# A change to a kernel

A Trainium2 kernel in raw Bass. Each change is traced through the code before it is run; then its result is given, and at the end why.

## The inputs

The reference program's inputs, by name, type and shape:

~~~text
L0_attn_x: float32 [1, 2048, 128]
L0_attn_Wq: float32 [128, 128]
L0_attn_bq: float32 [128]
L0_attn_Wk: float32 [128, 128]
L0_attn_bk: float32 [128]
L0_attn_Wv: float32 [128, 128]
L0_attn_bv: float32 [128]
L0_attn_Wo: float32 [128, 128]
L0_attn_bo: float32 [128]
L0_ffn_router_w: float32 [16, 128]
L0_ffn_gate_up_proj: float32 [16, 128, 256]
L0_ffn_down_proj: float32 [16, 128, 128]
L0_ffn_shared_gate_w: float32 [512, 128]
L0_ffn_shared_up_w: float32 [512, 128]
L0_ffn_shared_down_w: float32 [128, 512]
L0_c: float32 [1, 128]
L0_wmod: float32 [128, 768]
L1_attn_Wk: float32 [128, 16]
L1_attn_Wv: float32 [128, 16]
L1_attn_Wq: float32 [8, 128, 16]
L1_attn_Wp: float32 [128, 128]
L1_attn_bp: float32 [128]
L1_ffn_W_r: float32 [128, 128]
L1_ffn_W_k: float32 [128, 128]
L1_ffn_W_v: float32 [128, 128]
L1_ffn_mu_r: float32 [128]
L1_ffn_mu_k: float32 [128]
L1_c: float32 [1, 128]
L1_wmod: float32 [128, 768]
~~~

## The kernel

This version passes the check below. Parts that the changes do not touch are left out, as marked.

~~~python
import concourse.bass as bass
from concourse import mybir
from contextlib import ExitStack
F32 = mybir.dt.float32
BF16 = mybir.dt.bfloat16
U32 = mybir.dt.uint32
I32 = mybir.dt.int32
ALU = mybir.AluOpType
ACT = mybir.ActivationFunctionType
AX = mybir.AxisListType
S = 2048
CH = 512
EPS = 1e-5
NEG = -1e30
LEAD = {(L, u): 5 if L == 0 or u == 7 else 4 if u > 4 else 3 for L, n in ((0, 16), (1, 8)) for u in range(n)}
MOST = (3, 5)
LAG = 1
STORED = (16 * 7, 16 * 5)
LOADED = {"k": 96, "q": 192, "k1": 48, "q1": 96}
PARTS = {("k", c): 2 for c in range(4)} | {("q", 0): 2}
PICKED = (("k", 0), ("q", 0))
PART_OF = {"k": (0, 1, 2, 0, 1, 0), "q": (0, 0, 0, 1, 1, 2)}
GROUPS = ((0, 12, 0, 28), (12, 16, 28, 20))
NT = 48
SLOTS = (16, 8)
UNITS = ([(c, q) for c in range(4) for q in range(4)], [(c, q) for c in range(4) for q in range(2)])
DCOLS = (8, 16)
QUADS = (4, 2)
STEPS0 = 256
PO = {n: i + 1 for i, n in enumerate(("ones", "k1", "mh", "id0", "id", "h0", "va", "idb", "mq0", "mq",
                                      "it0", "it1", "ub0", "xp0", "ub"))}
SCALED = {n: i + 1 for i, n in enumerate(("wo", "bo", "bp", "wp", "wvv", "dn"))}
def kts(L, u):
    return 16 if L == 0 else 4 * (UNITS[1][u][0] + 1)
def first_col(L, u, kt):
    return 0 if L == 0 else max(0, 128 * (kt - 4 * UNITS[1][u][0]))
def score_tiles(L, u):
    if L == 0:
        pairs = [(qt, kb) for kb in range(4) for qt in range(4)] if u == 0 else [(qt, kb) for qt in range(4) for kb in range(4)]
        return [(qt, pair, kb) for qt, kb in pairs for pair in range(2)]
    return [(qt, pair, kb) for qt in range(4) for kb in range(UNITS[1][u][0] + 1) for pair in range(2)]
class Plan:
    def __init__(self):
        self.order, self.turn, self.used, self.over, self.full, self.fills = [], {}, {}, {}, {}, {}
        self.slot, self.split_eng, self.xh_prev, self.pv = {}, {}, {}, {}
        self.wide, self.masks = set(), {}
        self.xb = self.pvs = self.s_next = self.t_next = self.tails = 0
        self.xh_key = [None, None]
        self.n_eng = {"dv": 0, "po": 0}
        self.gate = {}
    def stage(self, *a):
        self.order.append(a)
    def take(self, key, bank, over=(), filled=True):
        n = self.used.get(bank, 0)
        self.used[bank] = n + 1
        if filled:
            self.full[key] = self.fills[bank] = self.fills.get(bank, 0) + 1
        self.turn[key] = (bank, n)
        if over:
            self.over[key] = [(b, self.used.get(b, 0)) for b in over]
    def next_t(self):
        self.t_next += 1
        return f"T{(self.t_next - 1) % 3}"
    def norm(self, st, c):
        if st in (0, 3):
            self.xh_prev[st, c] = self.xh_key[c % 2]
        self.stage("norm", st, c)
    def turn_h(self, st, c, bank, over=()):
        self.take(("turn", st, c), bank, over)
        if st in (0, 3):
            self.xh_key[c % 2] = ("turn", st, c)
        self.stage("turn", st, c)
    def project(self, kind, c, bank, half=None):
        self.slot[kind, c] = len(self.slot)
        self.take((kind, c), bank)
        self.stage("project", kind, c, half)
    def split(self, kind, c, eng):
        self.n_eng[eng] += 1
        self.split_eng[kind, c] = (eng, self.n_eng[eng])
        self.stage("split", kind, c)
def make_plan():
    P = Plan()
    loads = []
    def load_slabs():
        while loads:
            kind, c = loads.pop(0)
            if (kind, c) not in PICKED:
                P.stage("load", kind, c, 0)
    def load_rest(*chunks):
        for kind, c in chunks:
            P.stage("load", kind, c, 1)
    def project(kind, c, bank):
        P.project(kind, c, bank)
    def split(kind, c, eng):
        P.split(kind, c, eng)
        loads.append((kind, c))
    later, after, light = {}, {}, {}
    ready = {}
    def at(step, *fns, book=later):
        for fn in fns:
            book.setdefault(step, []).append(fn)
    def at_side(step, *fns):
        at(step, *fns, book=light)
    def beside(key, *a):
        P.take((key,) + a, P.next_t())
        P.stage(key, *a)
    def next_s():
        P.s_next += 1
        return f"S{(P.s_next - 1) % 2}"
    def between(key, *a):
        b = next_s()
        P.take((key,) + a, b, (b + "a", b + "b"))
        if key in ("up", "m1"):
            P.gate[(key,) + a] = len(P.gate) + 1
        P.stage(key, *a)
    def project_q(c, half):
        if half == 0:
            P.project("q", c, P.next_t(), half)
        else:
            P.stage("project", "q", c, half)
            P.split("q", c, "po")
            at_side(16 * c + 2, lambda: P.stage("load", "q", c, 0))
    def scaled_weights():
        beside("bias_v")
        P.stage("scale")
        for c in range(4):
            P.xb += 1
            P.stage("bias0", c)
    def route(s, c, wait=3):
        at_side(s, lambda: P.stage("stats", 1, c))
        at_side(s + 0.5, lambda: P.norm(1, c))
        at(s + wait, lambda: P.turn_h(1, c, P.next_t()))
        at(s + wait + 1, lambda: beside("logits", c))
        at_side(s + wait + 1.5, lambda: P.stage("top", c))
        at_side(s + wait + 2, lambda: P.stage("prep", c))
    def sort(s, g):
        t0, t1 = GROUPS[g][:2]
        at(s, lambda: beside("rank", g))
        for i, t in enumerate((1, 1.5, 2, 2.5, 3, 4)):
            at_side(s + t, lambda i=i: P.stage("place", g, i))
        for k, t in enumerate(range(t0, t1)):
            at_side(s + 3 + k / 2, lambda t=t: P.stage("scatter", g, t))
        for k in range(SLOTS[g]):
            at_side(s + 4.5 + k * (0.5 if g else 0.75), lambda k=k: P.stage("fetch", g, k, P.pvs))
        s += 4 + (t1 - t0) // 2
        at_side(s, lambda: P.stage("sorted", g))
        return s + 2
    def experts(s, g, pace):
        n = GROUPS[g][3] // 2
        def m0(p):
            if p < n:
                beside("m0", g, p)
        def m1(p):
            if 0 <= p < n:
                between("m1", g, p)
        def m2(p):
            if 0 <= p < n:
                beside("m2", g, p)
                for k in (2 * p + SLOTS[g], 2 * p + 1 + SLOTS[g]):
                    if k < GROUPS[g][3]:
                        P.stage("fetch", g, k, P.pvs)
# ... lines 162 to 167 left out
    def shared(s, c, apart):
        for bl in range(4):
            at(s + apart * bl, lambda bl=bl: between("up", c, bl))
        at(s + 4 * apart, lambda: between("down", c))
    def setup1(s, c):
        def accept():
            P.stage("accept", c)
            P.stage("stats", 2, c)
        def turn():
            P.turn_h(2, c, P.next_t())
            P.xb += 1
            P.stage("bias1", c)
        def rows():
            for kind in ("q1", "k1"):
                project(kind, c, P.next_t())
            for kind in ("q1", "k1"):
                split(kind, c, "dv")
            load_slabs()
            ready[c] = now[0] + (4 if c == 3 else 3)
        def values():
            beside("v1", c)
            P.stage("v1_copy", c)
# ... lines 190 to 195 left out
    def mix(s, c):
        def turn():
            P.turn_h(3, c, P.next_t())
            at_side(now[0] + 1, lambda: P.stage("mix_x", c))
            at(now[0] + 2, lambda: beside("mix_k", c), lambda: beside("mix_r", c), book=after)
            at(now[0] + 4, lambda: beside("mix_v", c), book=after)
        at_side(s + 1, lambda: P.stage("stats", 3, c))
        at_side(s + 3, lambda: P.norm(3, c))
        at(s + 5, turn, book=after)
# ... lines 205 to 246 left out
    for kind, pair, bank in (("k", 0, "S0a"), ("q", 0, "S0b"), ("k", 1, "S1b"), ("q", 1, "S1a")):
# ... lines 248 to 252 left out
    for kind, pair in (("k", 0), ("q", 0), ("k", 1), ("q", 1)):
# ... lines 254 to 256 left out
    def values(c):
        P.take(("v", c), ("O", "T2")[c % 2])
        P.stage("values", c)
# ... lines 260 to 274 left out
    def may_begin(L, u):
        return L == 0 or ready.get(UNITS[1][u][0], now[0] + 1) <= now[0]
    def may_score():
        if si[0] >= len(tiles):
            return False
        return may_begin(*tiles[si[0]][:2])
# ... lines 281 to 287 left out
        if si[0] == len(tiles) or tiles[si[0]][:2] != (L, u):
            P.stage("neg", L, u)
            def neg_turn():
                P.take(("neg", L, u), P.next_t())
                P.stage("neg_turn", L, u)
                out[L, u] = 1
            urgent.append((now[0] + 2, neg_turn))
    def tail(d):
        banks = ("O", "T0", "O", "T1", "T0", "O") + ("S0a", "S1a", "T2", "S0b", "S1b", "T0", "T1", "O") * 4
        parts = ("os", "o_turn", "w_turn", "y", "norm", "turn", "mix_x", "mix_k", "mix_r", "mix_v")
        for j in range(4):
            if 0 <= d - j < len(parts):
                part = parts[d - j]
                if part not in ("os", "norm", "mix_x"):
                    b = banks[P.tails]
                    P.take(("tail", part, j), b, (b[:2],) if b[0] == "S" else ())
                    P.tails += 1
                P.stage("tail", part, j)
    def finish(L, u):
        c, quad = UNITS[L][u]
        last = quad == QUADS[L] - 1
        if (L, u) == units[-1]:
            for d in range(3, 13):
                tail(d)
            return
        P.stage("os", L, u)
        def o_turn():
            (between if L == 1 and u < 6 else beside)("o_turn", L, u)
            if last:
                at(now[0] + (2 if u < 15 else 1), w_turn)
        def w_turn():
            beside("w_turn", L, c)
            at(now[0] + 1, y)
        def y():
            P.take(("y", L, c), P.next_t())
            P.stage("y", L, c, P.xb)
            after_chunk(L, c, now[0])
# ... lines 325 to 358 left out
    def do_light(half=0):
        for k in sorted(k for k in light if k <= now[0] + half):
            for fn in light.pop(k):
                fn()
    def do_later():
        if urgent and urgent[0][0] <= now[0]:
            urgent.pop(0)[1]()
            return
        for book in (later, after):
            k = min(book, default=now[0] + 1)
            if k <= now[0]:
                fn = book[k].pop(0)
                if not book[k]:
                    book.pop(k)
                fn()
                return
    def rate(L, J):
        k = 0
        for J2 in range(J, min(J + 24, len(steps))):
            due = sum(n for n, s0, of in zip(many, starts, units) if s0 - LEAD[of] <= J2 and may_begin(*of))
            k = max(k, -(-(due - si[0]) // (J2 - J + 1)))
        return min(k, MOST[L]) if may_score() else 0
# ... lines 381 to 395 left out
        elif i in (5, 7, 9, 11, 13, 15):
# ... lines 397 to 409 left out
        elif i in (25, 27, 29, 31):
# ... lines 411 to 419 left out
        L, u, _ = steps[min(J, len(steps) - 1)]
# ... lines 421 to 460 left out
    def __init__(self, engine, own):
        self.engine, self.own, self.n, self.met = engine, own, 0, {}
    def wait_ge(self, sem, value):
        if self.met.get(sem.name, 0) < value:
            self.engine.wait_ge(sem, value)
            self.met[sem.name] = value
    def tick(self, instruction):
        instruction.then_inc(self.own, 1)
        self.n += 1
    def settle(self):
        self.wait_ge(self.own, self.n)
def adaln_two_layers(nc, A, out):
    ctx = ExitStack()
    P = make_plan()
    order, turn = P.order, P.turn
    with ctx:
        def sb(name, shape, dt=F32):
            return ctx.enter_context(nc.sbuf_tensor(name, shape, dt))
        def pb(name, shape):
            return ctx.enter_context(nc.psum_tensor(name, shape, F32))
        def sem(name):
            return ctx.enter_context(nc.semaphore(name))
# ... lines 483 to 490 left out
        hT = sb("hT", [128, 1 + S])
        xh = sb("xh", [128, 8, 128])
        PT = [sb(f"PT{i}", [128, 1024]) for i in range(4)]
# ... lines 494 to 496 left out
        mv = sb("mv", [128, 16, 2])
        ve = sb("ve", [128, 16])
        rs = sb("rs", [128, 16])
        mh = sb("mh", [128, 4])
# ... lines 501 to 510 left out
        idf = sb("idf", [128, 128])
# ... lines 512 to 518 left out
        XP = sb("XP", [128, 16, 128])
        OH = sb("OH", [128, 16, 16])
# ... lines 521 to 523 left out
        LT = sb("LT", [128, 16, 16])
# ... lines 525 to 528 left out
        idxu = sb("idxu", [128, NT], U32)
        sgT, suT = sb("sgT", [128, CH]), sb("suT", [128, CH])
        sdT = sb("sdT", [128, 4, 128])
        wk1, wv1 = sb("wk1", [128, 16]), sb("wv1", [128, 16])
        wq1 = sb("wq1", [128, 128])
        wp1 = sb("wp1", [128, 128])
        wr, wkk, wvv = (sb(n, [128, 128]) for n in ("wr", "wkk", "wvv"))
        mur, muk, omr, omk = (sb(n, [128, 1]) for n in ("mur", "muk", "omr", "omk"))
        desc = sb("desc", [128, 16])
        cc = sb("cc", [128, 2])
        csg = sb("csg", [128, 2])
        cs = sb("cs", [128, 2])
        mc = sb("mc", [128, 2, 4])
        gB = sb("gB", [128, 4, 128])
        gH = sb("gH", [128, 2, 128])
        rows = sb("rows", [128, 2, 128])
        half_score = sb("half_score", [128, 16])
        kv = sb("kv", [128, 584])
        rk = sb("rk", [128, 208])
# ... lines 548 to 552 left out
        BANK = {r: pb(r, [128, CH])[:, :] for r in ("T0", "T1", "T2", "O")}
# ... lines 554 to 556 left out
        sorted_x = [nc.dram_tensor(f"sorted_x{g}", [GROUPS[g][3] * 128, 128], F32).ap() for g in range(2)]
        sorted_y = [nc.dram_tensor(f"sorted_y{g}", [GROUPS[g][3] * 128, 128], F32).ap() for g in range(2)]
        scratch = {n: nc.dram_tensor(f"rows_{n}", [3, 16 if n == "k1" else 128, S], BF16).ap() for n in ("q", "k", "q1", "k1")}
# ... lines 560 to 565 left out
        XS = Vf[:, 0:3584].rearrange("p (i n) -> p i n", n=128)
# ... lines 567 to 571 left out
        mt = Kf[:, 0:20 * CH].bitcast(F32).rearrange("p (a n) -> p a n", n=CH)
# ... lines 573 to 576 left out
        F_SPLIT = {0: PT[0][:, 0:CH], 1: PT[0][:, CH:], 2: Os[:, 0, :]}
        def split_memory(kind, c):
            n = P.slot[kind, c]
            rows = 16 if kind == "k1" else 128
            if n < 3:
                return n, 0, F_SPLIT[n][0:rows], PT[1 + n][0:rows, 0:768].bitcast(BF16).rearrange("p (s n) -> p s n", s=3)
            first = 3 if n % 2 else 4
            return 3 + n % 2, (n - first) // 2, qf[0:rows, n % 2, :], q3[0:rows, n % 2, :, :]
# ... lines 585 to 587 left out
        po_const, dv_const, late_made = sem("po_const"), sem("dv_const"), sem("late_made")
# ... lines 589 to 593 left out
        ln_stats, ln_scale, ln_normed = ([sem(f"ln_{n}{s}") for s in range(4)] for n in ("stats", "scale", "normed"))
        high_part = sem("high_part")
        low_parts = {"dv": sem("low_parts_dv"), "po": sem("low_parts_po")}
# ... lines 597 to 612 left out
        mix_x_act, mix_xk, mix_xr, mix_kk, mix_out, stored = (
            sem(n) for n in ("mix_x_act", "mix_xk", "mix_xr", "mix_kk", "mix_out", "stored"))
        xd = A["L0_attn_x"].rearrange("a (t p) n -> p (a t) n", p=128)
        off = lambda v: bass.IndirectOffsetOnAxis(ap=v, axis=0)
        def col(v):
            return v.rearrange("(n a) -> n a", a=1)
        def hc(c, a=0, b=CH):
            return hT[:, 1 + CH * c + a:1 + CH * c + b]
        def x_hat(s, t):
            return XP[:, t, :] if s in (1, 2) else xh[:, t % 8, :]
        def four(c):
            return slice(4 * c, 4 * c + 4)
        def global_unit(L, u):
            return u + 16 * L
        def step_no(L, j):
            return j + STEPS0 * L
        def shift_rows(L, u, h4):
            c, quad = UNITS[L][u]
            if L == 0:
                first = 64 * (h4 % 2) + 48
                return Qs[first:first + 3, 2 * quad + h4 // 2, CH * c:CH * c + CH]
            return Q1[96:99, 4 * quad + h4, CH * c:CH * c + CH]
        def tile(v, j):
            return v[:, 128 * j:128 * j + 128]
        def load_q(e, c, par, heads, loaded):
            cols = slice(CH * c, CH * c + CH)
            for j, part in enumerate((0, 0, 0, 1, 1, 2)):
                r0 = 64 * par + 8 * j
                src = scratch["q"][part, :, cols].rearrange("(d two h) n -> two d h n", two=2, h=8)[par]
                e.dma_start(Qs[r0:r0 + 8, heads, cols], src[:, heads, :]).then_inc(loaded, 16)
        def late_loads():
            return ((woT[:, :], A["L0_attn_Wo"]),
                    (boB[:, :], A["L0_attn_bo"].partition_broadcast(128)),
                    (bpB[:, :], A["L1_attn_bp"].partition_broadcast(128)),
                    (rwT[:, :], A["L0_ffn_router_w"]),
                    (sgT[:, :], A["L0_ffn_shared_gate_w"]), (suT[:, :], A["L0_ffn_shared_up_w"]),
                    (sdT[:, :, :], A["L0_ffn_shared_down_w"].rearrange("(b f) h -> f b h", f=128)),
                    (wk1[:, :], A["L1_attn_Wk"]), (wv1[:, :], A["L1_attn_Wv"]),
                    (wq1[:, :], A["L1_attn_Wq"].rearrange("c d q -> c (d q)")),
                    (wp1[:, :], A["L1_attn_Wp"]),
                    (wr[:, :], A["L1_ffn_W_r"]), (wkk[:, :], A["L1_ffn_W_k"]), (wvv[:, :], A["L1_ffn_W_v"]),
                    (mur[:, :], col(A["L1_ffn_mu_r"])), (muk[:, :], col(A["L1_ffn_mu_k"])))
        LD_W1 = 16 * 16
        def w_of(g, k):
            return Wt[g][k % SLOTS[g]]
        def two_before(g, p):
            return (g, p - 2) if p >= 2 else (0, GROUPS[0][3] // 2 - 2 + p) if g else None
        def two_tiles(v):
            return v.rearrange("p (k n) -> p k n", k=2)
        def pe_program(e):
            pe = Program(e, None)
            def opened(key):
                b, n = turn[key]
                pe.wait_ge(bank_free[b], n)
                for other, m in P.over.get(key, ()):
                    pe.wait_ge(bank_free[other], m)
                return BANK[b], bank_full[b]
            def done(key):
                b, n = turn[key]
                pe.wait_ge(bank_free[b], n + 1)
            def rows_in(c, quad, pair, kb):
                for kind, chunk in (("k", kb), ("q", c)):
                    if chunk == 0 and quad == 0:
                        done(("pick", kind, pair))
                    else:
                        pe.wait_ge(rows_loaded[kind, chunk, int(quad > 0 and (kind, chunk) in PARTS)], LOADED[kind])
            for name, *a in order:
# ... lines 680 to 786 left out
                elif name == "neg_turn":
                    L, u = a
                    U = global_unit(L, u)
# ... lines 790 to 796 left out
                elif name == "st":
# ... lines 798 to 805 left out
                    U = global_unit(L, u)
# ... lines 807 to 826 left out
                elif name == "pv":
# ... lines 828 to 833 left out
                    if L == 0:
                        pe.wait_ge(po_const, PO["va"])
                    d1 = DCOLS[L] + 1
                    last = (L, u) == (1, 7) and kt > 12
# ... lines 838 to 876 left out
                elif name == "tail" and ("tail",) + tuple(a) in turn:
# ... lines 878 to 880 left out
                    if part == "o_turn":
                        done(("o_more", j) if j else ("o", 1, 7))
                        e.transpose(out_, tile(Os[:, 1, :], j), idf[:, :]).then_inc(full, 1)
                    elif part == "w_turn":
                        done(("tail", "o_turn", j))
                        e.transpose(out_, vw[:, 1, j, :], idf[:, :]).then_inc(full, 1)
                    elif part == "y":
                        done(("tail", "w_turn", j))
                        e.matmul(out_, tile(vwT[:, 1, :], j), wp1[:, :], start=True, stop=True).then_inc(full, 1)
                    elif part == "turn":
                        pe.wait_ge(ln_normed[3], 3 + j + 1)
                        e.transpose(out_, x_hat(3, 12 + j), idf[:, :]).then_inc(full, 1)
                    elif part == "mix_k":
                        pe.wait_ge(mix_xk, 3 + j + 1)
                        e.matmul(out_, wkk[:, :], tile(mt[:, 6, :], j), start=True, stop=True).then_inc(full, 1)
                    elif part == "mix_r":
                        pe.wait_ge(mix_xr, 3 + j + 1)
                        e.matmul(out_, tile(mt[:, 5, :], j), wr[:, :], start=True, stop=True).then_inc(full, 1)
                    else:
                        pe.wait_ge(mix_kk, 3 + j + 1)
                        e.matmul(out_, tile(mt[:, 7, :], j), wvv[:, :], start=True, stop=True).then_inc(full, 1)
                elif name == "logits":
                    (c,) = a
                    bank, full = opened(("logits", c))
                    done(("turn", 1, c))
                    pe.wait_ge(ld_w1, LD_W1)
# ... lines 907 to 909 left out
                elif name == "up":
# ... lines 911 to 914 left out
                    two = Sb[turn["up", c, bl][0]]
                    e.matmul(two[:, 0, :], sgT[:, 128 * bl:128 * bl + 128], hc(c), start=True, stop=True).then_inc(gate_made, 1)
                    e.matmul(two[:, 1, :], suT[:, 128 * bl:128 * bl + 128], hc(c), start=True, stop=True).then_inc(full, 1)
                elif name == "down":
                    (c,) = a
# ... lines 920 to 928 left out
                elif name == "rank":
# ... lines 930 to 933 left out
                    pe.wait_ge(one_hot, t1 // 4)
                    pe.wait_ge(po_const, PO["ub"])
                    m = e.matmul(bank[:, 0:n], Ub[:, :], OHb[:, t0:t1, :].rearrange("p t n -> p (t n)"), start=True, stop=True)
                    for t in range(t0, t1 - 1):
# ... lines 938 to 990 left out
        def dv_program(e):
            dv = Program(e, dv_own)
            def filled(key):
                b, n = turn[key]
                dv.wait_ge(bank_full[b], P.full[key])
                return BANK[b], bank_free[b]
            def done(key):
                b, n = turn[key]
                dv.wait_ge(bank_free[b], n + 1)
            def passed(key):
                b, n = turn[key]
                dv.wait_ge(bank_full[b], P.full[key])
# ... lines 1003 to 1013 left out
            for name, *a in order:
# ... lines 1015 to 1052 left out
                elif name == "norm":
                    s, c = a
                    if s == 1:
                        if c < 3:
                            continue
                        dv.wait_ge(zero_x, 32)
                    dv.wait_ge(ln_scale[s], c + 1)
                    if P.xh_prev.get((s, c)):
                        passed(P.xh_prev[s, c])
# ... lines 1062 to 1064 left out
                elif name == "split":
                    kind, c = a
                    eng, k = P.split_eng[kind, c]
                    if eng == "dv":
# ... lines 1069 to 1073 left out
                        dv.settle()
                        e.tensor_tensor(parts[:, 2, :], f, parts[:, 1, :], ALU.subtract).then_inc(low_parts["dv"], 1)
                elif name == "pick" and a[0] == "q":
                    kind, pair = a
                    bank, free = filled(("pick", kind, pair))
                    e.tensor_copy(Qs[0:112, pair, 0:CH], bank[0:112, :]).then_inc(free, 1)
                elif name == "tail":
                    part, j = a
                    t = 12 + j
                    if part == "os" and j:
                        dv.wait_ge(pv_done, P.pv["tail", j])
                        if j == 1:
                            done(("o", 1, 7))
# ... lines 1087 to 1099 left out
                    elif part == "y":
# ... lines 1101 to 1103 left out
                        done(("tail", part, j))
                        dv.tick(e.bn_stats(st[:, t, :], xs[:, t, :]))
                        dv.settle()
                        e.bn_aggr(mv[:, t, :], st[:, t, :]).then_inc(ln_stats[3], 1)
                    elif part == "norm":
                        dv.wait_ge(ln_scale[3], 3 + j + 1)
                        if j == 0:
                            passed(("turn", 3, 1))
                        e.tensor_scalar(x_hat(3, t), xs[:, t, :], mv[:, t, 0:1], rs[:, t:t + 1], ALU.subtract, ALU.mult).then_inc(ln_normed[3], 1)
                    elif part == "mix_x":
                        hp = hT[:, CH * 3 + 128 * j:CH * 3 + 128 * j + 128]
                        for i, w, made in ((1, omk, mix_xk), (0, omr, mix_xr)):
                            dv.wait_ge(mix_x_act, 6 + 2 * j + 2 - i)
                            v = tile(mt[:, 5 + i, :], j)
                            e.scalar_tensor_tensor(v, hp, w[:, 0:1], v, ALU.mult, ALU.add).then_inc(made, 1)
                    elif part == "mix_v":
                        bank, free = filled(("tail", part, j))
                        done(("tail", "mix_r", j))
                        v = tile(mt[:, 9, :], j)
                        e.scalar_tensor_tensor(v, tile(mt[:, 8, :], j), 1.0, bank[:, 0:128], ALU.add, ALU.mult).then_inc(free, 1)
                        done(("tail", part, j))
                        e.tensor_tensor(xs[:, t, :], xs[:, t, :], v, ALU.add).then_inc(mix_out, 1)
                elif name == "s":
                    L, u, qt, pair, kb = a
# ... lines 1128 to 1132 left out
                elif name == "neg":
# ... lines 1134 to 1136 left out
                    U = global_unit(L, u)
# ... lines 1138 to 1166 left out
                elif name == "top":
# ... lines 1168 to 1174 left out
                    dv.settle()
                    dv.wait_ge(late_made, 2)
                    dv.tick(e.tensor_tensor(wv_, eq, b4(desc[:, :].unsqueeze(1)), ALU.mult))
                    dv.settle()
# ... lines 1179 to 1292 left out
        def ac_program(e):
            ac = Program(e, None)
            def filled(key):
                b, n = turn[key]
                ac.wait_ge(bank_full[b], P.full[key])
                return BANK[b], bank_free[b]
            def done(key):
                b, n = turn[key]
                ac.wait_ge(bank_free[b], n + 1)
            def passed(key):
                b, n = turn[key]
                ac.wait_ge(bank_full[b], P.full[key])
# ... lines 1305 to 1308 left out
            for name, *a in order:
# ... lines 1310 to 1318 left out
                elif name == "project" and a[2] != 0:
# ... lines 1320 to 1324 left out
                    if kind == "q":
                        ac.wait_ge(bq_scaled, 1)
                        e.activation(f, bank, ACT.Identity, bias=bqs[:, :], scale=8.0 ** -0.5).then_inc(free, 1)
                    elif kind == "k":
                        ac.wait_ge(ld_w0, 64)
                        e.activation(f, bank, ACT.Identity, bias=bk[:, :], scale=1.0).then_inc(free, 1)
                    else:
                        e.activation(f, bank[0:n_rows], ACT.Copy, scale=1.0 if kind == "k1" else 128.0 ** -0.5).then_inc(free, 1)
                    done((kind, c))
                    e.activation(parts[:, 0, :], f, ACT.Copy).then_inc(high_part, 1)
                elif name == "pick" and a[0] == "k":
                    kind, pair = a
                    bank, free = filled(("pick", kind, pair))
                    e.activation(Ks[0:112, pair, 0:CH], bank[0:112, :], ACT.Copy).then_inc(free, 1)
                elif name == "values":
                    (c,) = a
                    bank, free = filled(("v", c))
                    e.activation(Va[:, four(c), :, 0:8], bank.rearrange("p (t h d) -> p t h d", t=4, h=16), ACT.Copy).then_inc(free, 1)
                elif name == "gates":
                    bank, free = filled(("gates",))
                    e.activation(gf, bank, ACT.Copy).then_inc(free, 1)
                elif name == "bias_v":
                    bank, free = filled(("bias_v",))
                    e.activation(bvb[:, :], bank[:, 0:128], ACT.Copy).then_inc(free, 1)
                elif name == "rows":
                    bank, free = filled(("rows",))
                    e.activation(rows[:, 0, :], bank[:, 0:128], ACT.Copy)
                    e.activation(rows[:, 1, :], bank[:, 128:256], ACT.Copy, bias=1.0).then_inc(free, 1)
                elif name == "neg_turn":
                    L, u = a
                    bank, free = filled(("neg", L, u))
                    U = global_unit(L, u)
                    if U >= 2:
                        ac.wait_ge(shift_in[(U - 2) % 4], 64 * ((U - 2) // 4 + 1))
                    e.activation(nrow[:, U % 2, :], bank.bitcast(BF16)[0:12, 0:CH], ACT.Copy).then_inc(free, 1)
                elif name == "st":
                    L, j, u, kt, pair = a
                    J = step_no(L, j)
                    lo = first_col(L, u, kt)
                    if (L, j, pair) in P.wide:
                        _, free = filled(("st", L, j, 2 * pair))
                        ac.wait_ge(pv_done, J - 1)
                        both = PT[(2 * j + pair) % 4][:, :].rearrange("p (i n) -> p i n", i=2)[:, :, lo:CH]
                        e.activation(both, Sb[turn["st", L, j, 2 * pair][0]][:, :, lo:CH], ACT.Exp).then_inc(free, 1)
                        continue
                    for i in range(2):
                        bank, free = filled(("st", L, j, 2 * pair + i))
                        if J >= 2:
                            ac.wait_ge(pv_done, J - 1)
                        e.activation(PT[(2 * j + pair) % 4][:, CH * i + lo:CH * i + CH], bank[:, lo:CH], ACT.Exp).then_inc(free, 1)
                elif name == "tail":
                    part, j = a
                    if part == "os" and j == 0:
                        ac.wait_ge(pv_done, P.pv["tail", 0])
                        passed(("o_turn", 1, 5))
                        e.activation(Os[:, 1, :], Ob, ACT.Copy).then_inc(bank_free["O"], 1)
                    elif part == "w_turn":
                        bank, free = filled(("tail", part, j))
                        passed(("y", 1, 1))
                        e.activation(tile(vwT[:, 1, :], j), bank[:, 0:128], ACT.Copy).then_inc(free, 1)
                    elif part == "turn":
                        bank, free = filled(("tail", part, j))
                        e.activation(hc(3, 128 * j, 128 * j + 128), bank[:, 0:128], ACT.Identity, bias=mc[:, 1, 2:3], scale=mc[:, 1, 3:4]).then_inc(free, 1)
                    elif part == "mix_x":
                        done(("tail", "turn", j))
                        done(("mix_v", 1))
                        ac.wait_ge(mix_out, 2)
                        e.activation(tile(mt[:, 6, :], j), hc(3, 128 * j, 128 * j + 128), ACT.Copy, scale=muk[:, 0:1]).then_inc(mix_x_act, 1)
                        e.activation(tile(mt[:, 5, :], j), hc(3, 128 * j, 128 * j + 128), ACT.Copy, scale=mur[:, 0:1]).then_inc(mix_x_act, 1)
                    elif part == "mix_k":
                        bank, free = filled(("tail", part, j))
                        v = tile(mt[:, 7, :], j)
                        e.activation(v, bank[:, 0:128], ACT.Relu).then_inc(free, 1)
                        done(("tail", part, j))
                        e.activation(v, v, ACT.Square).then_inc(mix_kk, 1)
                    elif part == "mix_r":
                        bank, free = filled(("tail", part, j))
                        e.activation(tile(mt[:, 8, :], j), bank[:, 0:128], ACT.Tanh, scale=0.5).then_inc(free, 1)
                elif name == "os":
                    L, u = a
                    U = global_unit(L, u)
                    ac.wait_ge(pv_done, P.pv[L, u])
                    if U >= 2:
                        passed(("o_turn",) + (((0, U - 2) if U - 2 < 16 else (1, U - 18))))
                    e.activation(Os[:, u % 2, :], Ob, ACT.Copy).then_inc(bank_free["O"], 1)
                elif name == "w_turn":
                    L, c = a
# ... lines 1412 to 1414 left out
                    elif L == 1:
                        passed(("y", 0, c + 2))
                    e.activation(vwT[:, c % 2, :], bank, ACT.Copy).then_inc(free, 1)
                elif name == "o_turn":
                    L, u = a
                    if L == 0:
                        bank, free = filled(("o_turn", L, u))
                        if u >= 2:
                            ac.wait_ge(vw_made, u - 1)
                        e.activation(om[:, u % 2, :, :], bank.rearrange("p (x w) -> p x w", w=32)[:, :, 0:9], ACT.Copy).then_inc(free, 1)
                elif name == "y":
                    L, c, _ = a
                    if L == 0:
                        bank, free = filled(("y", L, c))
                        e.activation(vw[:, c % 2, :, :].rearrange("p q n -> p (q n)"), bank, ACT.Copy).then_inc(free, 1)
                elif name == "logits":
                    (c,) = a
                    bank, free = filled(("logits", c))
                    if c:
                        ac.wait_ge(one_hot, c)
                    e.activation(lg, bank[:, 0:64].rearrange("p (t n) -> p t n", t=4), ACT.Copy).then_inc(free, 1)
                elif name == "prep":
                    (c,) = a
                    ac.wait_ge(one_hot, c + 1)
                    e.activation(half_score[:, four(c)], lm[:, four(c)], ACT.Tanh, scale=0.5).then_inc(score, 1)
                elif name == "rank":
                    (g,) = a
                    bank, free = filled(("rank", g))
                    if g:
                        ac.wait_ge(expert_rows, g)
                    e.activation(rk[:, :], bank[:, 0:208], ACT.Copy).then_inc(free, 1)
                elif name == "up":
                    c, bl = a
                    ac.wait_ge(gate_made, P.gate["up", c, bl])
                    if ups:
                        done(("up",) + ups[-1])
                    ups.append((c, bl))
                    e.activation(bsg, Sb[turn["up", c, bl][0]][:, 0, :], ACT.Tanh, scale=0.5).then_inc(gate_tanh, 1)
                elif name == "m0":
                    g, p = a
                    bank, free = filled(("m0", g, p))
                    if two_before(g, p):
                        passed(("m1",) + two_before(g, p))
                    e.activation(hS[p % 2], bank[:, 0:256], ACT.Copy).then_inc(free, 1)
                elif name == "m1":
                    g, p = a
                    ac.wait_ge(gate_made, P.gate["m1", g, p])
                    if two_before(g, p):
                        done(("m1",) + two_before(g, p))
                    e.activation(tS[p % 2], Sb[turn["m1", g, p][0]][:, 0, 0:256], ACT.Tanh, scale=0.5).then_inc(gate_tanh, 1)
                elif name == "m2":
                    g, p = a
                    bank, free = filled(("m2", g, p))
                    e.activation(XS[:, 2 * p:2 * p + 2, :], two_tiles(bank[:, 0:256]), ACT.Copy, scale=0.5).then_inc(free, 1)
                elif name == "mix_x":
                    (c,) = a
# ... lines 1471 to 1474 left out
                    if c >= 2:
                        done(("mix_v", c - 2))
                        ac.wait_ge(mix_out, c - 1)
                    ac.wait_ge(late_made, 4)
                    ac.wait_ge(po_const, PO["h0"])
                    ac.wait_ge(pv_done, STEPS0)
                    e.activation(mt[:, s + 1, :], hc(c), ACT.Copy, scale=muk[:, 0:1]).then_inc(mix_x_act, 1)
                    e.activation(mt[:, s, :], hc(c), ACT.Copy, scale=mur[:, 0:1]).then_inc(mix_x_act, 1)
                elif name == "mix_k":
                    (c,) = a
                    bank, free = filled(("mix_k", c))
                    e.activation(mt[:, 5 * (c % 2) + 2, :], bank, ACT.Relu).then_inc(free, 1)
                elif name == "mix_r":
                    (c,) = a
                    bank, free = filled(("mix_r", c))
                    e.activation(mt[:, 5 * (c % 2) + 3, :], bank, ACT.Tanh, scale=0.5).then_inc(free, 1)
        def po_program(e):
            po = Program(e, po_own)
            def done(key):
                b, n = turn[key]
                po.wait_ge(bank_free[b], n + 1)
            def passed(key):
                b, n = turn[key]
                po.wait_ge(bank_full[b], P.full[key])
            e.memset(onesb[:, :], 1.0).then_inc(po_const, 1)
            po.wait_ge(po_const, PO["ones"])
            e.memset(K1[96:128, :].bitcast(U32), 0x3F803F80).then_inc(po_const, 1)
            po.wait_ge(po_const, PO["k1"])
            e.memset(mh[:, :], -0.5).then_inc(po_const, 1)
            e.memset(idf[:, :], 0.0).then_inc(po_const, 1)
            po.wait_ge(po_const, PO["id0"])
            e.affine_select(out=idf[:, :], in_=idf[:, :], compare_op=ALU.not_equal, fill=1.0, base=0, pattern=[[-1, 128]],
                            channel_multiplier=1).then_inc(po_const, 1)
            e.memset(hT[:, 0:1], 0.0).then_inc(po_const, 1)
            e.memset(Va[:, :, :, 8:9], 1.0).then_inc(po_const, 1)
            for name, *a in order:
                if name == "stats":
                    s, c = a
                    ts = four(c)
                    po.wait_ge(ln_stats[s], c + 1)
                    po.tick(e.tensor_scalar(ve[:, ts], mv[:, ts, 1], EPS, None, ALU.add))
                    po.settle()
                    po.wait_ge(po_const, PO["mh"])
                    e.tensor_tensor(rs[:, ts], ve[:, ts], mh[:, :], ALU.pow).then_inc(ln_scale[s], 1)
                elif name == "split":
                    kind, c = a
                    eng, k = P.split_eng[kind, c]
                    if eng == "po":
                        _, _, f, parts = split_memory(kind, c)
                        po.wait_ge(high_part, P.slot[kind, c] + 1)
                        po.tick(e.tensor_tensor(f, f, parts[:, 0, :], ALU.subtract))
                        po.settle()
                        po.tick(e.tensor_copy(parts[:, 1, :], f))
                        po.settle()
                        e.tensor_tensor(parts[:, 2, :], f, parts[:, 1, :], ALU.subtract).then_inc(low_parts["po"], 1)
                elif name == "st" and (a[0], a[1], a[4]) in P.masks:
                    L, j, u, kt, pair = a
                    for i in range(2):
                        done(("st", L, j, 2 * pair if (L, j, pair) in P.wide else 2 * pair + i))
                    lo = first_col(L, u, kt)
                    both = PT[(2 * j + pair) % 4][:, :].rearrange("p (i n) -> p i n", i=2)[:, :, lo:lo + 128]
                    e.affine_select(out=both, in_=both, compare_op=ALU.is_ge, fill=0.0, base=0, pattern=[[0, 2], [1, 128]],
                                    channel_multiplier=-1).then_inc(masked, 1)
                elif name == "tail" and a[0] == "y":
                    j = a[1]
                    t = slice(12 + j, 13 + j)
                    po.wait_ge(ln_stats[3], 3 + j + 1)
                    po.tick(e.tensor_scalar(ve[:, t], mv[:, t, 1], EPS, None, ALU.add))
                    po.settle()
                    e.tensor_tensor(rs[:, t], ve[:, t], mh[:, 0:1], ALU.pow).then_inc(ln_scale[3], 1)
                elif name == "constants":
                    po.wait_ge(po_const, PO["id"])
                    e.tensor_copy(idb[:, :], idf[:, :]).then_inc(po_const, 1)
                elif name == "late_pool":
                    e.memset(mq[:, :], 0.0).then_inc(po_const, 1)
                    po.wait_ge(po_const, PO["mq0"])
                    e.affine_select(out=mq[:, :], in_=mq[:, :], compare_op=ALU.is_ge, fill=NEG, base=0, pattern=[[-1, 128]],
                                    channel_multiplier=1).then_inc(po_const, 1)
                    e.iota(iti[:, 0:32], [[1, 32]], base=0, channel_multiplier=0).then_inc(po_const, 1)
                    e.iota(iti[:, 32:33], [[1, 1]], base=0, channel_multiplier=1).then_inc(po_const, 1)
                    e.memset(Ub[:, :], 1.0).then_inc(po_const, 1)
                    e.memset(XP[:, 0, :], 0.0).then_inc(po_const, 1)
                    po.wait_ge(po_const, PO["xp0"])
                    e.affine_select(out=Ub[:, :], in_=Ub[:, :], compare_op=ALU.is_gt, fill=0.0, base=0, pattern=[[1, 128]],
                                    channel_multiplier=-1).then_inc(po_const, 1)
                    for g in range(2):
                        e.dma_start(sorted_x3[g], XP[:, 0:1, :].to_broadcast([128, GROUPS[g][3], 128])).then_inc(zero_x, 16)
                elif name == "late_constants":
                    e.memset(V1[:, :, :], 1.0).then_inc(late_made, 1)
                    for n in range(16):
                        m = e.memset(desc[:, n:n + 1], float(16 - n))
                    m.then_inc(late_made, 1)
                    po.wait_ge(po_const, PO["ub"])
                    po.tick(e.memset(LT[:, :, :], 1.0))
                    e.tensor_copy(itf[:, :], iti[:, :]).then_inc(late_made, 1)
                    po.wait_ge(late_made, 3)
                    e.tensor_scalar(k128[:, :], itf[:, 0:16], 128.0, None, ALU.mult)
                    po.settle()
                    e.affine_select(out=LT[:, :, :], in_=LT[:, :, :], compare_op=ALU.is_gt, fill=0.0, base=0, pattern=[[1, 16], [-1, 16]],
                                    channel_multiplier=0)
                    po.wait_ge(ld_w1, LD_W1)
                    e.tensor_scalar(omr[:, :], mur[:, :], -1.0, 1.0, ALU.mult, ALU.add)
                    e.tensor_scalar(omk[:, :], muk[:, :], -1.0, 1.0, ALU.mult, ALU.add).then_inc(late_made, 1)
                elif name == "broadcast":
                    po.wait_ge(silu_done, 1)
                    po.wait_ge(dv_const, 1)
                    for l in range(2):
                        m = e.tensor_scalar(cb[:, l, :], onesf[:, :], cs[:, l:l + 1], None, ALU.mult)
                    m.then_inc(cb_made, 1)
                    po.wait_ge(ld_v, 32)
                    e.tensor_scalar(bvb[:, :], onesf[:, :], bv[:, 0:1], None, ALU.mult).then_inc(bv_made, 1)
                elif name == "gate_values":
                    done(("gates",))
# ... lines 1588 to 1597 left out
                    po.settle()
                    e.tensor_scalar(gH[:, :, :], gB[:, 1:4:2, :], 0.5, None, ALU.mult).then_inc(gates_made, 1)
                elif name == "scale":
                    po.wait_ge(gates_made, 1)
# ... lines 1602 to 1620 left out
                elif name == "neg":
                    L, u = a
                    po.wait_ge(neg_max, global_unit(L, u) + 1)
                    U = global_unit(L, u)
# ... lines 1625 to 1702 left out
        def sp_program(e):
            sp = Program(e, None)
            def done(key):
                b, n = turn[key]
                sp.wait_ge(bank_free[b], n + 1)
            def passed(key):
                b, n = turn[key]
                sp.wait_ge(bank_full[b], P.full[key])
# ... lines 1711 to 1719 left out
            for name, *a in order:
# ... lines 1721 to 1765 left out
                elif name == "neg_turn":
                    L, u = a
                    U = global_unit(L, u)
# ... lines 1769 to 1806 left out
        def _(e):
            sp_program(e)
        @block.tensor
        def _(e):
            pe_program(e)
        @block.vector
        def _(e):
            dv_program(e)
        @block.scalar
        def _(e):
            ac_program(e)
        @block.gpsimd
        def _(e):
            po_program(e)
_TURNED = ('L0_attn_Wq', 'L0_attn_Wk', 'L0_attn_Wv', 'L0_attn_Wo', 'L0_ffn_router_w', 'L0_ffn_shared_gate_w',
           'L0_ffn_shared_up_w', 'L0_ffn_shared_down_w', 'L1_ffn_W_r', 'L1_ffn_W_k', 'L1_ffn_W_v')
def kernel(**inputs):
# ... lines 1824 to 1832 left out
    for name in given:
# ... lines 1834 to 1840 left out
        args[name] = nc.dram_tensor(f"in_{name}", a.shape, _mybir.dt.from_np(a.dtype), kind="ExternalInput").ap()
    o = nc.dram_tensor("out_0", (1, 2048, 128), _mybir.dt.float32, kind="ExternalOutput").ap()
# ... lines 1843 to 1846 left out
~~~

## The check

Each version is built for the chip and then run in the instruction-level simulator with its race detector on. The run must end, and the outputs must be finite and agree with the reference within bounds. A version can fail by a data race, a semaphore race, a deadlock, NaN or inf, wrong values, a read of memory that it has not written, or a refusal by the build. The simulator fills memory that was never written with NaN and refuses most reads of bytes that still belong to an earlier tile.

## Change 1, to the kernel above

~~~diff
--- before.py
+++ after.py
@@ -1512,10 +1512,7 @@
                     s, c = a
                     ts = four(c)
                     po.wait_ge(ln_stats[s], c + 1)
-                    po.tick(e.tensor_scalar(ve[:, ts], mv[:, ts, 1], EPS, None, ALU.add))
-                    po.settle()
-                    po.wait_ge(po_const, PO["mh"])
-                    e.tensor_tensor(rs[:, ts], ve[:, ts], mh[:, :], ALU.pow).then_inc(ln_scale[s], 1)
+                    e.tensor_scalar(rs[:, ts], mv[:, ts, 1], EPS, -0.5, ALU.add, ALU.pow).then_inc(ln_scale[s], 1)
                 elif name == "split":
                     kind, c = a
                     eng, k = P.split_eng[kind, c]
@@ -1539,9 +1536,7 @@
                     j = a[1]
                     t = slice(12 + j, 13 + j)
                     po.wait_ge(ln_stats[3], 3 + j + 1)
-                    po.tick(e.tensor_scalar(ve[:, t], mv[:, t, 1], EPS, None, ALU.add))
-                    po.settle()
-                    e.tensor_tensor(rs[:, t], ve[:, t], mh[:, 0:1], ALU.pow).then_inc(ln_scale[3], 1)
+                    e.tensor_scalar(rs[:, t], mv[:, t, 1], EPS, -0.5, ALU.add, ALU.pow).then_inc(ln_scale[3], 1)
                 elif name == "constants":
                     po.wait_ge(po_const, PO["id"])
                     e.tensor_copy(idb[:, :], idf[:, :]).then_inc(po_const, 1)
~~~

### Trace

1. The hunks.
- Hunk 1, `stats` on Pool: an add into `ve[:, ts]`, a tick, a settle, a wait on `po_const` and a `tensor_tensor` pow against `mh` become one `tensor_scalar` from `mv[:, ts, 1]` to `rs[:, ts]`, with immediates EPS and -0.5. The increment of `ln_scale[s]` moves onto it.
- Hunk 2, tail `y` on Pool: the same for one column `t = slice(12 + j, 13 + j)`, incrementing `ln_scale[3]`.
- No PSUM bank or allocation changes. `ve` and `mh` stay allocated, and `mh` is still filled.

2. Is the value the same? Before, `ve = mv + EPS`, then `rs = ve ** mh` with `mh` equal to -0.5. Now op0 is add with 1e-5 and op1 is pow with -0.5. The first scalar goes with the first operator, so the result is (var + EPS) to the power -0.5. For variance 1 it is about 0.999995; for variance 0 the base is 1e-5 and the result about 316. No zero base appears. The operand order matches the two-operator form in `omr`, `-1.0, 1.0, ALU.mult, ALU.add`. The value is unchanged apart from possible rounding.

3. Are shapes and memories legal? For c=0, `four(0)` is 0:4; for c=2, 8:12; for c=3, 12:16. The input is [128, 4] with a step of two fp32 elements, since `mv` is [128, 16, 2], and the output is [128, 4] contiguous. In the tail, j=0 gives 12:13 and j=3 gives 15:16, so both sides are [128, 1]. All operands are SBUF fp32, so the rule in the Trainium skill's PSUM page against GpSimd operands in PSUM is not touched.

4. Does Pool accept pow as the second operator of `tensor_scalar`? The removed lines used pow on Pool in `tensor_tensor`, and `omr` uses two immediates on Pool. Neither line proves this exact combination. The Trainium skill does not say which instruction forms admit pow. This stays open as a build risk; no printed line shows a refusal.

5. Does the removed `po_const` wait matter? `PO["mh"]` is 3. The prologue already executes `po.wait_ge(po_const, PO["id0"])`, value 4, setting `met` to 4 before the order loop. The removed call with 3 therefore emitted no wait. It protected the read of `mh`, which is also gone. Later waits for `PO["id"]` (5) and `PO["mq0"]` (9) keep their counts, because no `po_const` increment is removed.

6. Does the removed settle leave a hazard? It ordered the add's write of `ve` before the pow's read. The new instruction has no intermediate in SBUF. The GPSIMD page of the Trainium skill says consecutive Pool instructions do not form a barrier between cores; here no second instruction reads the first.

7. Does the tick count still agree? `tick` increments `self.n` together with `po_own`. Each removed stats trip takes one from both. If n was 4 before a trip, the old code reached 5 and waited for 5; now n stays 4 and the next tick reaches 5 with its settle at 5. In `split` both intermediate ticks are settled. In `late_constants` the LT memset is ticked and `po.settle()` still stands before the select that reads LT. The Pool lines left out cannot be examined for reliance on the old settle.

8. Is `mv` ready and kept? The first trip waits for `ln_stats[s]` at 1, c=2 at 3, c=3 at 4. In the tail, DVE's `bn_aggr` increments `ln_stats[3]`, and Pool waits for `3 + j + 1`: 4 for j=0, 5 for j=1, 7 for j=3. Those waits remain directly before the new read. `ln_scale` now rises only when that read has completed, so a consumer past it is still ordered after the read of `mv`.

9. Is `rs` published correctly? DVE waits `ln_scale[s]` at `c + 1` in `norm` and `ln_scale[3]` at `3 + j + 1` in the tail. Each trip still gives one increment, attached to the instruction that writes `rs`. The tail needs 4 to 7 after three earlier stage-3 chunks; four trips supply 4, 5, 6 and 7. No wait starves. Columns written are the same, so no new write-after-read pair on `rs` arises beside those already ordered. The part of the Pool `norm` for s=1 is left out, but its increment count is unaffected.

10. Weighing. Data order, counts and numerics close. The riskiest new access is the direct `mv` to `rs` instruction; `po.wait_ge(ln_stats[s], c + 1)` closes its read, and the attached `ln_scale[s]` increment closes its write. The remaining doubt is a build refusal of pow in this Pool form, unsupported by any printed line. The forecast is a pass, with that refusal as the main alternative.

Verdict before the run: it passes the check (chance of passing: 60 in 100).

### Result

The version was refused by the build.

~~~text
AssertionError: tensor_scalar on nc.gpsimd: op0=add and op1=pow must each be one of bypass, add, subtract, mult, max, min, is_equal, is_gt, is_ge, is_le, is_lt, the Pool engine's TENSOR_SCALAR op set (neuron-cc: NCC_IXCG966 "Instruction engine check failed (Pool)"; a bit-vector op pair is a Vector-engine-only form there, NCC_IBIR766). not_equal and the bit-vector ops run on nc.vector.tensor_scalar; divide, pow, mod and abs_max on neither engine's tensor_scalar
  line 1838, in kernel: adaln_two_layers(nc, args, o)
  line 1813, in adaln_two_layers: @block.gpsimd
  line 1815, in _: po_program(e)
  line 1515, in po_program: e.tensor_scalar(rs[:, ts], mv[:, ts, 1], EPS, -0.5, ALU.add, ALU.pow).then_inc(ln_scale[s], 1)
~~~

## Why change 1 failed

Another version passed the same check. Against the failing version (the hunks that bear on the fault; 7 others are left out):

~~~diff
--- before.py
+++ after.py
@@ -1512,7 +1513,10 @@
                     s, c = a
                     ts = four(c)
                     po.wait_ge(ln_stats[s], c + 1)
-                    e.tensor_scalar(rs[:, ts], mv[:, ts, 1], EPS, -0.5, ALU.add, ALU.pow).then_inc(ln_scale[s], 1)
+                    po.tick(e.tensor_scalar(ve[:, ts], mv[:, ts, 1], EPS, None, ALU.add))
+                    po.settle()
+                    po.wait_ge(po_const, PO["mh"])
+                    e.tensor_tensor(rs[:, ts], ve[:, ts], mh[:, :], ALU.pow).then_inc(ln_scale[s], 1)
                 elif name == "split":
                     kind, c = a
                     eng, k = P.split_eng[kind, c]
@@ -1536,7 +1540,9 @@
                     j = a[1]
                     t = slice(12 + j, 13 + j)
                     po.wait_ge(ln_stats[3], 3 + j + 1)
-                    e.tensor_scalar(rs[:, t], mv[:, t, 1], EPS, -0.5, ALU.add, ALU.pow).then_inc(ln_scale[3], 1)
+                    po.tick(e.tensor_scalar(ve[:, t], mv[:, t, 1], EPS, None, ALU.add))
+                    po.settle()
+                    e.tensor_tensor(rs[:, t], ve[:, t], mh[:, 0:1], ALU.pow).then_inc(ln_scale[3], 1)
                 elif name == "constants":
                     po.wait_ge(po_const, PO["id"])
                     e.tensor_copy(idb[:, :], idf[:, :]).then_inc(po_const, 1)
~~~

The build reports the rewritten `stats` call: `e.tensor_scalar(rs[:, ts], mv[:, ts, 1], EPS, -0.5, ALU.add, ALU.pow)`. On `nc.gpsimd`, each operator of `tensor_scalar` must come from the Pool set that the message lists. `ALU.add` is in it and `ALU.pow` is not, so the assertion fires while `po_program(e)` is being traced. Operand shapes, semaphore values and timing play no part. The deciding rule comes from the message.

The tail `y` call uses the same operator pair for `rs[:, t]` and would meet the same refusal, but the build stopped at the first, so that one is not run.

The two printed hunks bring back the two-instruction form: `tensor_scalar` with `ALU.add` and no second operator into `ve`, then `tensor_tensor` with `ALU.pow` against `mh`, filled with -0.5. This is a cure. The power moves to an instruction form that the build accepted on Pool in the original kernel too, and `po.settle()` orders the write of `ve` before its read. The message also says that `nc.vector.tensor_scalar` does not take pow, so changing the engine alone would not have made this form legal.

On a chip. The build refuses this version, so no program exists and nothing reaches a chip.

The trace in hindsight. Step 4 asked the right question, "Does Pool accept pow as the second operator of `tensor_scalar`?", and left it "open as a build risk; no printed line shows a refusal". Step 10 then forecast a pass, treating the lack of a printed refusal as grounds for acceptance.

The printed code gave hints. The two printed Pool sites that raise to a power both used `tensor_tensor` with a constant tile `mh`, at the cost of a memset, a tick and a settle. The two-immediate example `omr` uses only `mult` and `add`. These lines suggest that a legal short form was missing, though they do not prove it; the operator list in the message decides.

Step 2 used `omr` for operand order, which is sound, but that example says nothing about pow. `PO["mh"]` is 3, `id0` is 4, the tail waits are 4 to 7, and each removed tick leaves `po_own` and `n` equal. No second fault was named.

To carry over. When a Pool `tensor_tensor` with `ALU.pow` is folded into a two-operator `tensor_scalar`, check each operator against the set allowed for that instruction on that engine. Acceptance of pow in `tensor_tensor` does not carry over to `tensor_scalar`.
